# A change to a kernel

A Trainium2 kernel in Tile. Each change is traced through the code before it is run; then its result is given, and at the end why.

## The inputs

The reference program's inputs, by name, type and shape:

~~~text
L0_attn_x: float32 [2, 1024, 256]
L0_attn_Wq: float32 [256, 256]
L0_attn_Wk: float32 [256, 256]
L0_attn_Wv: float32 [256, 256]
L0_attn_Wp: float32 [256, 256]
L0_attn_bp: float32 [256]
L0_ffn_W_fc: float32 [1024, 256]
L0_ffn_W_proj: float32 [256, 1024]
L1_attn_wq_a: float32 [192, 256]
L1_attn_q_a_ln_w: float32 [192]
L1_attn_wq_b: float32 [3072, 192]
L1_attn_wkv_a: float32 [128, 256]
L1_attn_kv_a_ln_w: float32 [64]
L1_attn_wkv_b: float32 [4096, 64]
L1_attn_wo: float32 [256, 2048]
L1_ffn_w1: float32 [704, 256]
L1_ffn_w2: float32 [704, 256]
L1_ffn_w3: float32 [256, 704]
~~~

## The kernel

This version passes the check below. Parts that the changes do not touch are left out, as marked.

~~~python
from contextlib import ExitStack
import concourse.bass as bass
import concourse.tile as tile
from concourse import mybir
from concourse._compat import with_exitstack
from concourse.masks import make_identity
F32 = mybir.dt.float32
BF16 = mybir.dt.bfloat16
AF = mybir.ActivationFunctionType
ALU = mybir.AluOpType
AX = mybir.AxisListType
P = 128
B, S, E = 2, 1024, 256
NT = B * S // P
TB = S // P
KC = E // P
SC = 512
H0, D0 = 16, 16
HID0 = 1024
NH, NOPE, ROPE, VH = 16, 128, 64, 128
LQ, LKV = 192, 64
# ... lines 22 to 29 left out
def two_layers(ctx: ExitStack, tc: tile.TileContext, a: dict, out: bass.AP):
# ... lines 31 to 33 left out
    const = ctx.enter_context(tc.tile_pool(name="const", bufs=1))
    small = ctx.enter_context(tc.tile_pool(name="small", bufs=8))
    main = ctx.enter_context(tc.tile_pool(name="main", bufs=1))
    x_sb = main.tile([P, NT, E], F32, tag="x", name="x_sb")
    for g in range(4):
        nc.sync.dma_start(x_sb[:, 4 * g : 4 * g + 4, :], x_d[:, 4 * g : 4 * g + 4, :])
    ident = const.tile([P, P], F32, tag="ident", name="ident")
    make_identity(nc, ident)
    maskz = const.tile([P, SC], BF16, tag="maskz", name="maskz")
    nc.gpsimd.memset(maskz, 0.0)
    nc.gpsimd.affine_select(
        out=maskz[:, SC - P :], in_=maskz[:, SC - P :], compare_op=ALU.is_ge, fill=MASKED, base=0,
        pattern=[[-1, P]], channel_multiplier=1,
    )
    zeros = const.tile([P, 1], BF16, tag="zeros", name="zeros")
    nc.gpsimd.memset(zeros, 0.0)
    ones = const.tile([P, P], F32, tag="ones", name="ones")
    nc.gpsimd.memset(ones, 1.0)
    eps = {}
    for key, v in (("ln", 1e-5), ("rms0", 1.1920929e-07), ("rms1", 1e-6)):
        eps[key] = const.tile([P, 1], F32, tag=f"eps_{key}", name=f"eps_{key}")
        nc.gpsimd.memset(eps[key], v)
    turn = [0]
    def copy_out(dst, src, scale=None):
        turn[0] += 1
        if turn[0] % 2:
            if scale is None:
                nc.vector.tensor_copy(dst, src)
            else:
                nc.vector.tensor_scalar(dst, src, scale, None, ALU.mult)
        else:
            nc.scalar.activation(dst, src, AF.Copy, scale=1.0 if scale is None else scale)
    def layernorm_T(scratch, xnT, ps_bank):
        mv = scratch.tile([P, NT, 2], F32, tag="ln_mv", name="ln_mv")
        rstd = scratch.tile([P, NT], F32, tag="ln_rstd", name="ln_rstd")
        for g in range(4):
            for n in range(4 * g, 4 * g + 4):
                st = small.tile([P, 6], F32, tag="ln_st", name="ln_st")
                nc.vector.bn_stats(st, x_sb[:, n, :])
                nc.vector.bn_aggr(mv[:, n, :], st)
            r = rstd[:, 4 * g : 4 * g + 4]
            nc.scalar.activation(r, mv[:, 4 * g : 4 * g + 4, 1], AF.Sqrt, bias=eps["ln"])
            nc.vector.reciprocal(r, r)
            for n in range(4 * g, 4 * g + 4, 2):
                pt = ps_bank("t")
                for k in range(2):
                    xn = scratch.tile([P, E], F32, tag="xn", name="xn")
                    nc.vector.tensor_scalar(
                        xn, x_sb[:, n + k, :], mv[:, n + k, 0:1], rstd[:, n + k : n + k + 1],
                        ALU.subtract, ALU.mult,
                    )
                    for kc in range(KC):
                        nc.tensor.transpose(
                            pt[:, (2 * kc + k) * P : (2 * kc + k + 1) * P],
                            xn[:, kc * P : (kc + 1) * P], ident,
                        )
                copy_out(
# ... lines 91 to 121 stand in the diff
        stage = []
        for i in range(3):
            t = l0.tile([P, H0, GC], F32, tag=f"stage{i}", name=f"stage{i}")
            nc.gpsimd.memset(t, 0.0 if i == 0 else 1.0)
            stage.append(t)
        nmx = []
        for k in range(2):
            t = l0.tile([P, TB, P], F32, tag=f"nmx{k}", name=f"nmx{k}")
# ... lines 130 to 203 stand in the diff
                    pt[:, j * P : (j + 1) * P], vT[:, (4 * half + j) * P : (4 * half + j + 1) * P], ident
                )
            nc.scalar.copy(
                values[g][:, 4 * half : 4 * half + 4, :].rearrange("p j d -> p (j d)"), pt
            )
        def quad(t, c, rows=32):
            return t[32 * c : 32 * c + rows]
        MAXIMA = [(3, 0), (2, 0), (1, 0), (0, 0)] + [(i, 0) for i in range(4, 8)] + [
            (i, SC) for i in (7, 6, 5, 4)
        ]
        WEIGHTS = [(0, j) for j in range(4)] + [(1, j) for j in range(8)]
        WIDTH = [512, 384, 256, 128] + [512] * 4 + [512, 384, 256, 128]
# ... lines 216 to 222 stand in the diff
                nc.tensor.matmul(
                    t[:, :w], quad(q, c, D0)[:, i * P : (i + 1) * P], quad(k, c, D0)[:, k0 : k0 + w],
                    start=True, stop=True, tile_position=(32 * c, 0),
                )
                tiles.append(t)
            def reduce():
# ... lines 229 to 235 stand in the diff
                        )
                    else:
# ... lines 238 to 256 stand in the diff
                nc.tensor.matmul(
                    t[:, c % 2, :w], quad(k, c, D0 + 1)[:, j * P : (j + 1) * P],
                    quad(q, c, D0 + 1)[:, at : at + w],
                    start=True, stop=True, tile_position=(32 * c, 0),
                )
            def weights():
                nc.scalar.activation(p[:, pair[0] : pair[0] + 2, :w], t[:, :, :w], AF.Exp)
                if j >= 4 * iq:
                    nc.gpsimd.affine_select(
                        out=p[:, pair[0] : pair[0] + 2, :P], in_=p[:, pair[0] : pair[0] + 2, :P],
                        compare_op=ALU.is_ge, fill=0.0, base=0,
                        pattern=[[0, 2], [1, P]], channel_multiplier=-1,
                    )
            return weights
        def product(g, n, part):
# ... lines 272 to 282 stand in the diff
                    quad(box["o"], c)[:, SC - w + lo : SC - w + hi],
                    values[g][:, j, 32 * c : 32 * c + 32], p[:, c, lo:hi],
# ... lines 285 to 296 stand in the diff
                nc.tensor.transpose(pt[:, i * P : (i + 1) * P], o[:, i * P : (i + 1) * P], ident)
# ... lines 298 to 304 stand in the diff
            )
        def project_out(b, i):
# ... lines 307 to 313 stand in the diff
            def rest():
                po = ps_bank()
                for m in range(2):
                    nc.tensor.matmul(
                        po[:, :E], ctxT[:, m, :], wp[:, m, :], start=(m == 0), stop=(m == 1)
                    )
# ... lines 320 to 418 stand in the diff
        l1t = phase.enter_context(tc.tile_pool(name="l1t", bufs=2))
        big = phase.enter_context(tc.tile_pool(name="big", bufs=3))
        dram = scope.enter_context(tc.tile_pool(name="dram1", bufs=1, space=bass.MemoryType.DRAM))
        ps = phase.enter_context(tc.tile_pool(name="ps", bufs=2, space=bass.MemoryType.PSUM))
        def big_tile(shape, name):
            return big.tile(shape, F32, tag="big", name=name)
        def ps_wide():
            return ps.tile([P, 2 * SC], F32, tag="wide", name="ps_wide")
        def ps_bank(tag):
            return ps.tile([P, SC], F32, tag=tag, name=f"ps_{tag}")
        wa = l1t.tile([P, KC, LQ + LKV + ROPE], F32, tag="wa", name="wa", bufs=1)
        nc.sync.dma_start(wa, a["wa"])
        w1 = l1t.tile([P, KC, HID1P], F32, tag="w1", name="w1", bufs=1)
        nc.scalar.dma_start(w1, a["w1"])
        w2 = l1t.tile([P, KC, HID1P], F32, tag="w2", name="w2", bufs=1)
        nc.gpsimd.dma_start(w2, a["w2"])
        w3 = l1t.tile([P, HC1, E], F32, tag="w3", name="w3", bufs=1)
        nc.scalar.dma_start(w3, a["w3"])
        cosk = l1t.tile([P, TB, 32], F32, tag="cosk", name="cosk", bufs=1)
        nc.sync.dma_start(cosk, a["cosk"])
        sink = l1t.tile([P, TB, 32], F32, tag="sink", name="sink", bufs=1)
        nc.sync.dma_start(sink, a["sink"])
        lnq = l1t.tile([RC, 2], F32, tag="lnq", name="lnq", bufs=1)
        nc.sync.dma_start(lnq, a["lnq"])
        lnkv = l1t.tile([P, LKV], F32, tag="lnkv", name="lnkv", bufs=1)
        nc.sync.dma_start(lnkv, a["lnkv"])
        wpe = l1.tile([RC, 2, NPAIR, P], F32, tag="wpe", name="wpe")
        nc.gpsimd.dma_start(wpe, a["wpe"])
        xnT = main.tile([P, KC, B * S], F32, tag="xnT", name="xnT1")
        layernorm_T(l1t, xnT, ps_bank)
        qa = l1t.tile([P, NT, LQ], F32, tag="qa", name="qa", bufs=1)
        ckv = l1t.tile([P, NT, LKV + ROPE], F32, tag="ckv", name="ckv", bufs=1)
        ssq = l1t.tile([P, NT], F32, tag="ssq", name="ssq", bufs=1)
        ssk = l1t.tile([P, NT], F32, tag="ssk", name="ssk", bufs=1)
        for n in range(NT):
            pa = ps_bank("o")
            for kc in range(KC):
                nc.tensor.matmul(
                    pa[:, : LQ + LKV + ROPE], xnT[:, kc, n * P : (n + 1) * P], wa[:, kc, :],
                    start=(kc == 0), stop=(kc == KC - 1),
                )
            nc.vector.tensor_copy(qa[:, n, :], pa[:, :LQ])
            nc.vector.tensor_copy(ckv[:, n, :], pa[:, LQ : LQ + LKV + ROPE])
            jq = l1t.tile([P, LQ], F32, tag="sg", name="jq")
            nc.scalar.activation(jq, pa[:, :LQ], AF.Square, accum_out=ssq[:, n : n + 1])
            jk = l1t.tile([P, LKV], F32, tag="sg", name="jk")
            nc.scalar.activation(jk, pa[:, LQ : LQ + LKV], AF.Square, accum_out=ssk[:, n : n + 1])
        for ss, width in ((ssq, LQ), (ssk, LKV)):
            nc.scalar.activation(ss, ss, AF.Sqrt, bias=eps["rms1"], scale=1.0 / width)
            nc.vector.reciprocal(ss, ss)
        nc.vector.tensor_scalar(ssq, ssq, QK_SCALE, None, ALU.mult)
        def ternary1(w, key):
            n = w.shape[1]
            tot = small.tile([P, 1], F32, tag="tot", name="tot")
            nc.vector.tensor_reduce(tot, w, AX.X, ALU.add, apply_absolute_value=True)
            pt = ps_bank("t")
            nc.tensor.matmul(pt[:, 0:1], ones, tot, start=True, stop=True)
            th = small.tile([P, 2], F32, tag="th", name="th")
            nc.vector.tensor_scalar(
                th[:, 0:1], pt[:, 0:1], 1.0 / (HID1 * E), 1e-8, ALU.mult, ALU.add
            )
            nc.vector.tensor_scalar(th[:, 1:2], th[:, 0:1], -0.5, None, ALU.mult)
            nc.vector.tensor_scalar(th[:, 0:1], th[:, 0:1], 0.5, None, ALU.mult)
            neg = big_tile([P, n], f"neg_{key}")
            nc.gpsimd.tensor_scalar(neg, w, th[:, 1:2], None, ALU.is_lt)
            nc.vector.scalar_tensor_tensor(w, w, th[:, 0:1], neg, ALU.is_gt, ALU.subtract)
# ... lines 485 to 487 left out
        x1 = dram.tile([B * S, E], F32, tag="x1", name="x1")
        x1_d = x1.rearrange("(n p) e -> p n e", p=P)
        for n in range(B * S // SC):
            hid = big_tile([P, HC1, SC], f"hid_{n}")
            for hc in range(HC1):
                pw = ps_wide()
                for i, w in enumerate((w1, w2)):
                    for kc in range(KC):
                        nc.tensor.matmul(
                            pw[:, i * SC : (i + 1) * SC], w[:, kc, hc * P : (hc + 1) * P],
                            xnT[:, kc, n * SC : (n + 1) * SC],
                            start=(kc == 0), stop=(kc == KC - 1),
                        )
                sg = l1t.tile([P, SC], F32, tag="sg", name="sg")
                nc.scalar.activation(sg, pw[:, :SC], AF.Sigmoid)
                nc.vector.tensor_tensor(hid[:, hc, :], sg, pw[:, SC:], ALU.mult)
            for t in range(4):
                po = ps_bank("o")
                for hc in range(HC1):
                    nc.tensor.matmul(
                        po[:, :E], hid[:, hc, t * P : (t + 1) * P], w3[:, hc, :],
                        start=(hc == 0), stop=(hc == HC1 - 1),
                    )
                xt = x_sb[:, 4 * n + t, :]
                nc.vector.tensor_tensor(xt, xt, po[:, :E], ALU.add)
            nc.sync.dma_start(x1_d[:, 4 * n : 4 * n + 4, :], x_sb[:, 4 * n : 4 * n + 4, :])
        qnT = main.tile([RC, 2, B * S], F32, tag="xnT", name="qnT")
        for n in range(NT):
            nc.gpsimd.tensor_scalar(qa[:, n, :], qa[:, n, :], ssq[:, n : n + 1], None, ALU.mult)
        for n in range(0, NT, 4):
            for c in range(2):
                pt = ps_bank("t")
                for k in range(4):
                    nc.tensor.transpose(
                        pt[:RC, k * P : (k + 1) * P], qa[:, n + k, c * RC : (c + 1) * RC], ident
                    )
                nc.vector.tensor_scalar(
                    qnT[:, c, n * P : (n + 4) * P], pt[:RC, :], lnq[:, c : c + 1], None, ALU.mult
                )
        kv = l1t.tile([P, NT, LKV], F32, tag="kv", name="kv", bufs=1)
        for n in range(NT):
            nc.vector.scalar_tensor_tensor(
                kv[:, n, :], ckv[:, n, 0:LKV], ssk[:, n : n + 1], lnkv, ALU.mult, ALU.mult
# ... lines 531 to 533 left out
        for b in range(B):
            n0, n1 = b * TB, (b + 1) * TB
            even, odd = pe[:, n0:n1, :, 0], pe[:, n0:n1, :, 1]
            r = [l1t.tile([P, TB, 32], F32, tag=f"rk{i}", name=f"rk{i}", bufs=1) for i in range(4)]
            nc.gpsimd.tensor_tensor(r[0], even, cosk, ALU.mult)
            nc.gpsimd.tensor_tensor(r[1], odd, sink, ALU.mult)
            nc.gpsimd.tensor_tensor(r[2], odd, cosk, ALU.mult)
            nc.gpsimd.tensor_tensor(r[3], even, sink, ALU.mult)
            nc.gpsimd.tensor_tensor(ckv[:, n0:n1, LKV : LKV + 32], r[0], r[1], ALU.subtract)
            nc.gpsimd.tensor_tensor(ckv[:, n0:n1, LKV + 32 :], r[2], r[3], ALU.add)
        kT = l1.tile([P, B * S], F32, tag="kT", name="kT")
        for n in range(0, NT, 4):
            pt = ps_bank("t")
            for k in range(4):
                nc.tensor.transpose(pt[:, k * P : (k + 1) * P], ckv[:, n + k, :], ident)
# ... lines 549 to 558 left out
        for p in range(NPAIR):
# ... lines 560 to 562 left out
            ):
                t[key] = l1t.tile(shape, F32, tag=key, name=key)
                nc.sync.dma_start(t[key], a[key][:, 2 * p : 2 * p + 2, :])
            pm = ps_bank("t")
            for c in range(2):
                for hh in range(2):
                    at = c * P + hh * LKV
# ... lines 570 to 574 left out
            pv = ps_bank("t")
# ... lines 576 to 582 left out
        att = scope.enter_context(tc.tile_pool(name="att1", bufs=2))
# ... lines 584 to 590 left out
        def query_half(b, i, g):
            tok = slice((b * TB + i) * P, (b * TB + i + 1) * P)
            box = {}
            def begin():
                if g == 0:
                    qc[b, i] = att.tile([P, 2, 2, QP, P], F32, tag="qc", name="qc")
                    for key in ("cosq", "sinq"):
                        box[key] = att.tile([P, P], F32, tag=key, name=key)
                        nc.sync.dma_start(box[key], a[key][:, i * P : (i + 1) * P])
                    qc[b, i, "trig"] = box
                box.update(qc[b, i, "trig"])
            def project(key, w):
                def f(r):
                    if r == 0:
                        box[key] = bank("t")
                    for c in range(2):
                        nc.tensor.matmul(
                            box[key][:, r * P : (r + 1) * P], w[:, c, QP * g + r, :], qnT[:, c, tok],
                            start=(c == 0), stop=(c == 1),
                        )
                return [lambda r=r: f(r) for r in range(QP)]
            def rotate():
                pw = box["pe"]
# ... lines 614 to 620 left out
                for hh in range(2):
                    for x in range(2):
                        at = 64 * x + 32 * hh
# ... lines 624 to 643 left out
        def scores(s, h, n0):
            w = P * (s.i + 1)
            n1 = min(n0 + SC, w)
            if n0 == 0:
                s.p = att.tile([P, S], F32, tag="p", name="p", bufs=4)
                s.nmax = None
            sc = bank("s")
            nc.tensor.matmul(
                sc[:, : n1 - n0], qc[s.b, s.i][:, s.g, h // QP, h % QP, :],
                kT[:, s.b * S + n0 : s.b * S + n1], start=True, stop=True,
            )
            nmax = small.tile([P, 1], F32, tag="nmax", name="nmax")
            mask = maskz[:, SC - (n1 - n0) :] if n1 == w else zeros.to_broadcast([P, n1 - n0])
            nc.vector.tensor_tensor_reduce(
                s.p[:, n0:n1], sc[:, : n1 - n0], mask, -1.0, 3.0e38 if n0 == 0 else s.nmax,
                ALU.add, ALU.min, nmax,
            )
            s.nmax = nmax
            if n1 == w:
                p, rsum = s.p, s.rsum[:, h : h + 1]
                nc.scalar.activation(
                    p[:, :w], p[:, :w], AF.Exp, bias=nmax, scale=-1.0, accum_out=rsum
                )
# ... lines 667 to 676 left out
        def inverse_T(s):
            pr = bank("t")
# ... lines 679 to 684 left out
        def product(s, sb):
            if sb == 0:
                s.o = ps.tile([P, 4, SC], F32, tag="o", name="ps_o", bufs=1)
            for hh in range(2):
                for c in range(4):
                    nc.tensor.matmul(
                        s.o[64 * hh : 64 * hh + 64, c, : QP * 32],
                        vrep[32 * c : 32 * c + 32, s.b * 32 + sb, :],
                        s.pT[32 * c : 32 * c + 32, sb, QP * hh : QP * hh + QP, :],
                        start=(sb == 0), stop=(sb == s.nsb - 1), tile_position=(32 * c, 64 * hh),
                    )
# ... lines 696 to 702 left out
        def output(s0, s1):
            n = s0.b * TB + s0.i
            box = {}
            def f(r):
                if r == 0:
                    box["o"] = bank("t")
                    box["x"] = att.tile([P, E], F32, tag="xin", name="xin")
                    nc.sync.dma_start(box["x"], x1_d[:, n, :])
                nc.tensor.matmul(
                    box["o"][:, :E], (s0, s1)[r // QP].xT[:, r % QP, :], wvo[:, r, :],
                    start=(r == 0), stop=(r == NPAIR - 1),
                )
            def done():
# ... lines 716 to 718 left out
        with tc.manual_schedule():
            for g in range(2):
                begin, pe_, rot, lat, copy = query_half(*blocks[0], g)
# ... lines 722 to 731 left out
            for at in range(len(steps) + 2):
# ... lines 733 to 735 left out
                if s is not None and s.g == 0:
                    nxt = blocks[at // 2 + 1] if at // 2 + 1 < len(blocks) else None
                if prev is not None:
                    late[1].append(lambda: inverse(prev))
                if s is not None and nxt is not None:
                    begin, pe_, rot, lat, copy = query_half(*nxt, s.g)
# ... lines 742 to 745 left out
                if older is not None and older.g == 1:
                    ops, done = output(oldest, older)
# ... lines 748 to 768 left out
def _layout(i):
# ... lines 770 to 774 left out
    for key in ("q", "k", "v"):
        a[f"w{key}"] = rows_first(i[f"L0_attn_W{key}"].T)
    a["wp"] = rows_first(i["L0_attn_Wp"].T)
    a["bp"] = np.tile(i["L0_attn_bp"], (P, 1))
# ... lines 779 to 781 left out
    wb = i["L1_attn_wq_b"].reshape(NH, NOPE + ROPE, LQ)
# ... lines 783 to 792 left out
    for key in ("w1", "w2"):
# ... lines 794 to 821 left out
~~~

## The check

Each version is built for the chip and then run in the instruction-level simulator with its race detector on. The run must end, and the outputs must be finite and agree with the reference within bounds. A version can fail by a data race, a semaphore race, a deadlock, NaN or inf, wrong values, a read of memory that it has not written, or a refusal by the build. The simulator fills memory that was never written with NaN and refuses most reads of bytes that still belong to an earlier tile. Tile gives a tile its slot at its first write; tiles of one tag take their slots in the order in which the code first writes them, while other ready work may be reordered; a deadlock over slots is found when the kernel is built. The race detector takes semaphore waits and drains, with what follows from them, as order. Queue order serves between TensorE's matmuls and transposes, except in the row-tile case below; on another engine it does not order a compute instruction's write after an earlier compute instruction's read, whatever the distance. It also counts as data races, when nothing orders them, two engines on one PSUM bank and 32-partition quadrant, reads included; two matmuls from different row tiles of one tiling mode into one bank and quadrant; and two Pool instructions in which different Q7 cores both read or both write the same 16 partitions, the cores being counted from each operand's start partition. A wait on an engine's compute instruction covers its earlier compute instructions. Most reads of SBUF or PSUM bytes last written under another tensor's name are refused, padding included.

## Change 1, to the kernel above

~~~diff
--- before.py
+++ after.py
@@ -91,31 +91,30 @@
                     xnT[:, :, n * P : (n + 2) * P], pt.rearrange("p (c t) -> p c t", c=KC)
                 )
     with ExitStack() as scope:
-        w0 = scope.enter_context(tc.tile_pool(name="w0", bufs=1))
+        l0 = scope.enter_context(tc.tile_pool(name="l0", bufs=1))
+        l0t = scope.enter_context(tc.tile_pool(name="l0t", bufs=2))
         ps0 = scope.enter_context(tc.tile_pool(name="ps0", bufs=1, space=bass.MemoryType.PSUM))
-        phase = ExitStack()
-        l0 = phase.enter_context(tc.tile_pool(name="l0", bufs=1))
-        dram = phase.enter_context(tc.tile_pool(name="dram0", bufs=1, space=bass.MemoryType.DRAM))
-        first = ExitStack()
-        l0t = first.enter_context(tc.tile_pool(name="l0a", bufs=2))
+        dram = scope.enter_context(tc.tile_pool(name="dram0", bufs=1, space=bass.MemoryType.DRAM))
         NG = 4 * B
         GC = 4 * D0
         def ps_pair():
             return ps0.tile([P, 2, SC], F32, tag="s", name="ps_s", bufs=2)
-        def ps_bank(_=None):
+        def ps_bank():
             return ps0.tile([P, SC], F32, tag="m", name="ps_m", bufs=3)
+        def temp(name):
+            return l0t.tile([P, SC], F32, tag="temp", name=name, bufs=6)
         wqkv = l0.tile([P, 3, KC, E], F32, tag="wqkv", name="wqkv")
-        for i, key in enumerate(("wq", "wk", "wv")):
+        for i, key in ((1, "wk"), (0, "wq"), (2, "wv")):
             nc.scalar.dma_start(wqkv[:, i], a[key])
-        wp = w0.tile([P, KC, E], F32, tag="wp", name="wp")
+        wfc = l0.tile([P, KC, HID0], F32, tag="wfc", name="wfc")
+        nc.gpsimd.dma_start(wfc, a["wfc"])
+        wpr = l0.tile([P, HID0 // P, E], F32, tag="wpr", name="wpr")
+        nc.gpsimd.dma_start(wpr, a["wpr"])
+        wp = l0.tile([P, KC, E], F32, tag="wp", name="wp")
         nc.gpsimd.dma_start(wp, a["wp"])
-        bp = w0.tile([P, E], F32, tag="bp", name="bp")
+        bp = l0.tile([P, E], F32, tag="bp", name="bp")
         nc.gpsimd.dma_start(bp, a["bp"])
-        wfc = w0.tile([P, KC, HID0], F32, tag="wfc", name="wfc")
-        nc.gpsimd.dma_start(wfc, a["wfc"])
-        wpr = w0.tile([P, HID0 // P, E], F32, tag="wpr", name="wpr")
-        nc.gpsimd.dma_start(wpr, a["wpr"])
-        half1 = w0.tile([P, P], BF16, tag="half1", name="half1")
+        half1 = l0.tile([P, P], BF16, tag="half1", name="half1")
         nc.gpsimd.memset(half1, 0.0)
         nc.gpsimd.memset(half1[0:64, 0:64], 1.0)
         nc.gpsimd.memset(half1[64:128, 64:128], 1.0)
@@ -130,74 +129,99 @@
             nc.gpsimd.memset(t, 0.0)
             nmx.append(t)
         xnT = main.tile([P, KC, B * S], F32, tag="xnT", name="xnT0")
-        layernorm_T(l0t, xnT, ps_bank)
-        for n in range(NT):
-            nc.gpsimd.tensor_tensor(x_sb[:, n, :], x_sb[:, n, :], bp, ALU.add)
+        mv = l0.tile([P, NT, 2], F32, tag="ln_mv", name="ln_mv")
+        rstd = l0.tile([P, NT], F32, tag="ln_rstd", name="ln_rstd")
+        def ln_stats(g):
+            for n in range(4 * g, 4 * g + 4):
+                st = small.tile([P, 6], F32, tag="ln_st", name="ln_st")
+                nc.vector.bn_stats(st, x_sb[:, n, :])
+                nc.vector.bn_aggr(mv[:, n, :], st)
+            r = rstd[:, 4 * g : 4 * g + 4]
+            nc.scalar.activation(r, mv[:, 4 * g : 4 * g + 4, 1], AF.Sqrt, bias=eps["ln"])
+        def ln_rstd(g):
+            r = rstd[:, 4 * g : 4 * g + 4]
+            nc.vector.reciprocal(r, r)
+        def ln_turn(n):
+            pt = ps_bank()
+            for k in range(2):
+                xn = l0t.tile([P, E], F32, tag="xn", name="xn", bufs=3)
+                nc.vector.tensor_scalar(
+                    xn, x_sb[:, n + k, :], mv[:, n + k, 0:1], rstd[:, n + k : n + k + 1],
+                    ALU.subtract, ALU.mult,
+                )
+                for kc in range(KC):
+                    nc.tensor.transpose(
+                        pt[:, (2 * kc + k) * P : (2 * kc + k + 1) * P],
+                        xn[:, kc * P : (kc + 1) * P], ident,
+                    )
+            nc.scalar.copy(xnT[:, :, n * P : (n + 2) * P], pt.rearrange("p (c t) -> p c t", c=KC))
         def ternary(w):
-            n = w.shape[1]
-            wb = l0t.tile([P, n], BF16, tag="q_wb", name="q_wb")
-            nc.scalar.copy(wb, w)
-            ab = l0t.tile([P, n], BF16, tag="q_ab", name="q_ab")
-            nc.scalar.activation(ab, wb, AF.Abs)
-            tot = ps_bank()
-            nc.tensor.matmul(tot[:, :n], half1, ab, start=True, stop=True)
-            sc = l0t.tile([P, n], BF16, tag="q_sc", name="q_sc")
-            nc.vector.tensor_scalar(sc, tot[:, :n], 1.0 / 64, 1e-8, ALU.mult, ALU.max)
-            th = l0t.tile([P, n], F32, tag="q_th", name="q_th")
-            nc.gpsimd.tensor_scalar(th, sc, 0.5 + 1.0 / 512, None, ALU.mult)
-            pos = l0t.tile([P, n], F32, tag="q_pos", name="q_pos")
-            nc.vector.tensor_tensor(pos, wb, th, ALU.is_gt)
-            neg = l0t.tile([P, n], F32, tag="q_neg", name="q_neg")
-            nc.vector.scalar_tensor_tensor(neg, th, -1.0, wb, ALU.mult, ALU.is_gt)
-            nc.gpsimd.tensor_tensor(pos, pos, neg, ALU.subtract)
-            nc.gpsimd.tensor_tensor(pos, pos, sc, ALU.mult)
-            nc.gpsimd.tensor_tensor(pos, pos, w, ALU.subtract)
-            nc.gpsimd.tensor_tensor(w, w, pos, ALU.add)
-        rows = {}
-        def project(b, i, m):
-            proj = l0.tile([P, S], F32, tag="proj", name=f"proj{i}_{b}_{m}", bufs=3)
-            pw = ps_pair()
-            for n in range(2):
-                at = b * S + n * SC
+            t = {}
+            def begin():
+                t["wb"] = l0t.tile([P, SC], BF16, tag="q_wb", name="q_wb", bufs=1)
+                nc.scalar.copy(t["wb"], w)
+                t["ab"] = l0t.tile([P, SC], BF16, tag="q_ab", name="q_ab", bufs=1)
+                nc.scalar.activation(t["ab"], t["wb"], AF.Abs)
+            def scale():
+                tot = ps_bank()
+                nc.tensor.matmul(tot, half1, t["ab"], start=True, stop=True)
+                t["sc"] = l0t.tile([P, SC], BF16, tag="q_sc", name="q_sc", bufs=1)
+                nc.vector.tensor_scalar(t["sc"], tot, 1.0 / 64, 1e-8, ALU.mult, ALU.max)
+                t["th"] = temp("q_th")
+                nc.gpsimd.tensor_scalar(t["th"], t["sc"], 0.5 + 1.0 / 512, None, ALU.mult)
+            def pick():
+                pos = temp("q_pos")
+                nc.vector.tensor_tensor(pos, t["wb"], t["th"], ALU.is_gt)
+                neg = temp("q_neg")
+                nc.vector.scalar_tensor_tensor(neg, t["th"], -1.0, t["wb"], ALU.mult, ALU.is_gt)
+                nc.gpsimd.tensor_tensor(pos, pos, neg, ALU.subtract)
+                nc.gpsimd.tensor_tensor(pos, pos, t["sc"], ALU.mult)
+                nc.gpsimd.tensor_tensor(pos, pos, w, ALU.subtract)
+                nc.gpsimd.tensor_tensor(w, w, pos, ALU.add)
+            return begin, scale, pick
+        rows, pend = {}, {}
+        def project(b, i, m, n=None):
+            if (b, i, m) not in pend:
+                pend[b, i, m] = ps_pair()
+            pw = pend[b, i, m]
+            for k in range(2) if n is None else (n,):
+                at = b * S + k * SC
                 for kc in range(KC):
                     nc.tensor.matmul(
-                        pw[:, n, :], wqkv[:, i, kc, m * P : (m + 1) * P],
+                        pw[:, k, :], wqkv[:, i, kc, m * P : (m + 1) * P],
                         xnT[:, kc, at : at + SC], start=(kc == 0), stop=(kc == KC - 1),
                     )
-            copy_out(proj, pw.rearrange("p n s -> p (n s)"), 0.25 if i == 0 else None)
+        def project_done(b, i, m):
+            pw = pend.pop((b, i, m)).rearrange("p n s -> p (n s)")
+            proj = l0t.tile([P, S], F32, tag="four", name=f"proj{i}_{b}_{m}", bufs=4)
+            if m:
+                nc.scalar.activation(proj, pw, AF.Copy, scale=0.25 if i == 0 else 1.0)
+            elif i == 0:
+                nc.vector.tensor_scalar(proj, pw, 0.25, None, ALU.mult)
+            else:
+                nc.vector.tensor_copy(proj, pw)
             if m == 0:
                 rows[b, i] = dram.tile([2 * P, S], F32, tag=f"rows{b}{i}", name=f"rows{b}{i}")
             nc.sync.dma_start(rows[b, i][m * P : (m + 1) * P, :], proj)
-        for i in (1, 0, 2):
-            for m in range(2):
-                project(0, i, m)
-        for c in range(KC):
-            for h in range(2):
-                ternary(wfc[:, c, h * SC : (h + 1) * SC])
-        for c in range(4):
-            ternary(wpr[:, 2 * c : 2 * c + 2, :].rearrange("p c e -> p (c e)"))
-        first.close()
-        l0t = phase.enter_context(tc.tile_pool(name="l0t", bufs=2))
         heads, values = {}, {}
-        def gather(g):
+        def gather(g, i):
             b, h4 = divmod(g, 4)
-            got = []
-            for i in (1, 0, 2):
-                st = stage[i]
-                src = rows[b, i].rearrange("(j d) t -> d j t", d=D0)
-                for c in range(4):
-                    at = 256 * c + GC * h4
-                    nc.sync.dma_start(st[32 * c : 32 * c + D0], src[:, :, at : at + GC])
-                t = l0t.tile([P, S], F32, tag=f"head{i}", name=f"head{i}_{g}", bufs=2 if i == 2 else 3)
-                (nc.vector if g == 0 and i < 2 else nc.gpsimd).tensor_copy(
-                    t.rearrange("p (t j) -> p t j", j=H0), st.rearrange("p j t -> p t j")
-                )
-                got.append(t)
-            heads[g] = got
+            st = stage[i]
+            src = rows[b, i].rearrange("(j d) t -> d j t", d=D0)
+            for c in range(4):
+                at = 256 * c + GC * h4
+                nc.sync.dma_start(st[32 * c : 32 * c + D0], src[:, :, at : at + GC])
+            t = l0t.tile([P, S], F32, tag=f"head{i}", name=f"head{i}_{g}", bufs=1 if i == 2 else 3)
+            to, fro = t.rearrange("p (t j) -> p t j", j=H0), st.rearrange("p j t -> p t j")
+            if g == 0 and i == 1:
+                nc.vector.tensor_copy(to, fro)
+            else:
+                nc.gpsimd.tensor_copy(to, fro)
+            heads[g, i] = t
         def turn_values(g, half):
             if half == 0:
                 values[g] = l0t.tile([P, TB, P], F32, tag="v", name=f"v_{g}")
-            vT = heads[g][2]
+            vT = heads[g, 2]
             pt = ps_bank()
             for j in range(4):
                 nc.tensor.transpose(
@@ -216,7 +240,7 @@
         def maxima(g, n, pair):
             i, k0 = MAXIMA[n]
             w = WIDTH[n]
-            k, q, _ = heads[g]
+            k, q = heads[g, 1], heads[g, 0]
             tiles = []
             for c in pair:
                 t = ps_bank()
@@ -229,7 +253,7 @@
                 for c, t in zip(pair, tiles):
                     dst = nmx[g % 2][:, i, 32 * c + D0 : 32 * c + D0 + 1]
                     if k0 + w == (i + 1) * P:
-                        junk = l0t.tile([P, SC], F32, tag="junk", name="junk")
+                        junk = temp("junk")
                         nc.vector.tensor_tensor_reduce(
                             junk[:, :w], t[:, :w], maskz[:, SC - w :], -1.0, dst if k0 else 3.0e38,
                             ALU.add, ALU.min, dst,
@@ -238,19 +262,20 @@
                         nc.vector.tensor_reduce(dst, t[:, :w], AX.X, ALU.max, negate=True)
             return reduce
         def finish(g, half):
-            q = heads[g][1][:, half * SC : (half + 1) * SC]
+            q = heads[g, 0][:, half * SC : (half + 1) * SC]
             pt = ps_bank()
             for i in range(4):
                 nc.tensor.transpose(pt[:, i * P : (i + 1) * P], nmx[g % 2][:, 4 * half + i, :], ident)
             nc.vector.tensor_tensor(q, q, pt, ALU.add)
-        held, box, ctx_n = {}, {}, {}
+        held, box = {}, {}
+        ctx_n = l0.tile([P, TB, E], F32, tag="ctx_n", name="ctx_n")
         def scores(g, n, pair):
             iq, j = WEIGHTS[n]
-            k, q, _ = heads[g]
+            k, q = heads[g, 1], heads[g, 0]
             w = WIDTH[n]
             at = (4 * iq + 4) * P - w
             if (g, n) not in held:
-                held[g, n] = l0t.tile([P, 4, SC], F32, tag="p", name="p", bufs=4)
+                held[g, n] = l0t.tile([P, 4, SC], F32, tag="p", name="p", bufs=3)
             p = held[g, n]
             t = ps_pair()
             for c in pair:
@@ -272,11 +297,11 @@
             iq, j = WEIGHTS[n]
             w = WIDTH[n]
             cut = w // 2 if w > 256 and j else w
-            lo, hi = ((0, cut), (cut, w))[part]
+            lo, hi = {0: (0, cut), 1: (cut, w), None: (0, w)}[part]
             if lo == hi:
                 return
             p = held[g, n]
-            if j == 0 and part == 0:
+            if j == 0 and lo == 0:
                 box["o"] = ps0.tile([P, SC], F32, tag="o", name="ps_o")
             for c in range(4):
                 nc.tensor.matmul(
@@ -285,12 +310,10 @@
                     start=(j == 0), stop=(j == 4 * iq + 3), tile_position=(0, 32 * c),
                 )
         def take(g, iq):
-            box["oT", g, iq] = l0t.tile([P, SC], F32, tag="oT", name="oT")
+            box["oT", g, iq] = temp("oT")
             nc.scalar.copy(box["oT", g, iq], box["o"])
         def close(g, iq):
             b, h4 = divmod(g, 4)
-            if iq == 0 and h4 == 0:
-                ctx_n[b] = l0.tile([P, TB, E], F32, tag=f"ctx_n{b}", name=f"ctx_n{b}")
             o = box.pop(("oT", g, iq))
             pt = ps_bank()
             for i in range(4):
@@ -298,7 +321,7 @@
             got = pt.rearrange("p (i c r) -> p i c r", i=4, c=4)
             rinv = l0t.tile([P, 4, 4], F32, tag="rinv0", name="rinv0")
             nc.vector.reciprocal(rinv, got[:, :, :, D0])
-            to = ctx_n[b][:, 4 * iq : 4 * iq + 4, :].rearrange("p i (c h d) -> p i c h d", c=4, h=4)
+            to = ctx_n[:, 4 * iq : 4 * iq + 4, :].rearrange("p i (c h d) -> p i c h d", c=4, h=4)
             nc.vector.tensor_tensor(
                 to[:, :, :, h4, :], got[:, :, :, :D0],
                 rinv.unsqueeze(3).to_broadcast([P, 4, 4, D0]), ALU.mult,
@@ -307,7 +330,7 @@
             pt = ps_bank()
             for m in range(2):
                 nc.tensor.transpose(
-                    pt[:, m * P : (m + 1) * P], ctx_n[b][:, i, m * P : (m + 1) * P], ident
+                    pt[:, m * P : (m + 1) * P], ctx_n[:, i, m * P : (m + 1) * P], ident
                 )
             ctxT = l0t.tile([P, 2, P], F32, tag="ctxT", name="ctxT")
             nc.scalar.copy(ctxT.rearrange("p m t -> p (m t)"), pt[:, : 2 * P])
@@ -320,99 +343,175 @@
                 xt = x_sb[:, b * TB + i, :]
                 nc.vector.tensor_tensor(xt, xt, po[:, :E], ALU.add)
             return rest
+        NH0 = HID0 // P
+        def ffn(n):
+            f = {}
+            def up(hc):
+                if hc == 0:
+                    f["acc"] = l0t.tile([P, SC], F32, tag="acc", name="acc")
+                if hc % 2 == 0:
+                    f["h", hc // 2] = l0t.tile([P, 2, SC], F32, tag="four", name="hT", bufs=4)
+                ph = ps_bank()
+                for kc in range(KC):
+                    nc.tensor.matmul(
+                        ph, wfc[:, kc, hc * P : (hc + 1) * P], xnT[:, kc, n * SC : (n + 1) * SC],
+                        start=(kc == 0), stop=(kc == KC - 1),
+                    )
+                h = f["h", hc // 2][:, hc % 2, :]
+                nc.vector.scalar_tensor_tensor(h, ph, 0.0, ph, ALU.max, ALU.mult)
+                if hc == 0:
+                    nc.gpsimd.tensor_tensor(f["acc"], h, h, ALU.mult)
+                else:
+                    sq = temp("sq")
+                    nc.gpsimd.tensor_tensor(sq, h, h, ALU.mult)
+                    nc.gpsimd.tensor_tensor(f["acc"], f["acc"], sq, ALU.add)
+            def stat():
+                pr = ps_bank()
+                for t in range(4):
+                    nc.tensor.matmul(
+                        pr[:, t : t + 1], f["acc"][:, t * P : (t + 1) * P], ones[:, 0:1],
+                        start=True, stop=True,
+                    )
+                f["rn"] = small.tile([P, 4], F32, tag="rn", name="rn")
+                nc.scalar.activation(f["rn"], pr[:, 0:4], AF.Sqrt, bias=eps["rms0"], scale=1.0 / HID0)
+                nc.vector.reciprocal(f["rn"], f["rn"])
+            def down(t):
+                po = ps_bank()
+                for hc in range(NH0):
+                    nc.tensor.matmul(
+                        po[:, :E], f["h", hc // 2][:, hc % 2, t * P : (t + 1) * P], wpr[:, hc, :],
+                        start=(hc == 0), stop=(hc == NH0 - 1),
+                    )
+                if t == 0:
+                    stat()
+                xt = x_sb[:, 4 * n + t, :]
+                nc.vector.scalar_tensor_tensor(
+                    xt, po[:, :E], f["rn"][:, t : t + 1], xt, ALU.mult, ALU.add
+                )
+            return [(1.7, lambda hc=hc: up(hc)) for hc in range(NH0)] + [
+                (3.4, lambda t=t: down(t)) for t in range(4)
+            ]
+        fill = [x for n in range(B * S // SC) for x in ffn(n)]
+        weight_steps = []
+        for w in [wfc[:, c, h * SC : (h + 1) * SC] for h in range(2) for c in range(KC)] + [
+            wpr[:, 2 * c : 2 * c + 2, :].rearrange("p c e -> p (c e)") for c in range(4)
+        ]:
+            weight_steps += ternary(w)
         with tc.manual_schedule():
-            gather(0)
-            gather(1)
-            rest = None
+            ln_stats(0)
+            ln_stats(1)
+            ln_rstd(0)
+            ln_turn(0)
+            ln_turn(2)
+            project(0, 1, 0, 0)
+            project(0, 1, 1, 0)
+            ln_rstd(1)
+            ln_turn(4)
+            ln_turn(6)
+            for m in range(2):
+                project(0, 1, m, 1)
+                project_done(0, 1, m)
+            for m in range(2):
+                project(0, 0, m)
+                project_done(0, 0, m)
+            gather(0, 1)
+            gather(0, 0)
+            ln_stats(2)
+            ln_stats(3)
+            ln_rstd(2)
+            ln_turn(8)
+            ln_turn(10)
+            for m in range(2):
+                project(0, 2, m)
+                project_done(0, 2, m)
+            gather(0, 2)
+            ln_rstd(3)
+            ln_turn(12)
+            ln_turn(14)
+            gather(1, 1)
+            gather(1, 0)
+            todo = [(1, i, m) for i in (1, 0, 2) for m in range(2)]
+            for k in todo[:2]:
+                project(*k)
+                project_done(*k)
+            rest, credit = None, 0.0
             for g in range(-1, NG + 1):
+                this, nxt = 0 <= g < NG, g + 1 < NG
                 for n in range(12 if g < NG else 2):
-                    this, nxt = 0 <= g < NG, g + 1 < NG
-                    todo = []
-                    for a_, b_ in (((0, 1), (2, 3)), ((2, 3), (0, 1))):
-                        after = []
-                        if nxt:
-                            after.append(maxima(g + 1, n, a_))
+                    k = 12 * g + n - 2
+                    pv = (lambda part: product(k // 12, k % 12, part)) if 0 <= k < 12 * NG else None
+                    more = False
+                    if this:
+                        credit += 1.25 * (0.5 + WIDTH[n] / 768)
+                        more = bool(fill) and credit > 0.5 * fill[0][0]
+                    if g == -1:
+                        for pair in ((0, 1), (2, 3)):
+                            maxima(0, n, pair)()
+                    elif nxt:
+                        for part, (a_, b_) in enumerate((((0, 1), (2, 3)), ((2, 3), (0, 1)))):
+                            after = [maxima(g + 1, n, a_), scores(g, n, b_)]
+                            for f in after:
+                                f()
+                            if pv and not more:
+                                pv(part)
+                            elif pv and part == 0:
+                                pv(None)
+                    else:
                         if this:
-                            after.append(scores(g, n, b_))
-                        for f in after:
-                            f()
-                        k = 12 * g + n - 2
-                        if 0 <= k < 12 * NG:
-                            product(k // 12, k % 12, a_[0] // 2)
-                            if a_[0] and k % 12 in (3, 11):
-                                take(k // 12, (k % 12) // 8)
-                    if n == 0 and 0 <= g and g + 2 < NG:
-                        gather(g + 2)
-                    if g == -1 and n % 2 == 0:
-                        project(1, (1, 0, 2)[n // 4], n // 2 % 2)
-                    if nxt and n == 6:
-                        finish(g + 1, 0)
-                    if this and n == 1:
-                        finish(g, 1)
-                    if (nxt or g == -1) and n in (8, 10):
-                        turn_values(g + 1, (n - 8) // 2)
-                    if this and n == 6:
-                        close(g, 0)
-                    if n == 1 and g > 0:
-                        done = g - 1
-                    if n == 2 and 0 < g < NG:
-                        close(g - 1, 1)
+                            after = [scores(g, n, pair) for pair in ((2, 3), (0, 1))]
+                            for f in after:
+                                f()
+                        pv(None)
+                    if k >= 0 and k % 12 in (3, 11):
+                        take(k // 12, (k % 12) // 8)
+                    if more:
+                        cost, f = fill.pop(0)
+                        credit -= cost
+                        f()
                     if rest is not None:
                         rest()
                         rest = None
-                    if 4 <= g < 8 and n in (4, 9):
-                        at = 2 * (g - 4) + (n == 9)
+                    if g == -1:
+                        if n % 2 == 0 and len(todo) > 2:
+                            k_ = todo.pop(2)
+                            project(*k_)
+                            project_done(*k_)
+                        for t in range(NT * n // 12, NT * (n + 1) // 12):
+                            nc.gpsimd.tensor_tensor(x_sb[:, t, :], x_sb[:, t, :], bp, ALU.add)
+                    if g <= 0:
+                        weight_steps.pop(0)()
+                    if this and n == 0 and g + 2 < NG:
+                        gather(g + 2, 1)
+                        gather(g + 2, 0)
+                    if this and n == 1:
+                        finish(g, 1)
+                    if nxt and n == 6:
+                        finish(g + 1, 0)
+                    if nxt and n in (8, 10):
+                        turn_values(g + 1, (n - 8) // 2)
+                    if n == 11 and g + 2 < NG:
+                        gather(g + 2, 2)
+                    if this and n == 6:
+                        close(g, 0)
+                    if 0 < g < NG and n == 2:
+                        close(g - 1, 1)
+                    if g == 4 and n in (3, 4, 5, 7, 8, 9, 10):
+                        at = {3: 0, 4: 1, 5: 2, 7: 4, 8: 5, 9: 6, 10: 7}[n]
                         rest = project_out(0, at)
+                        if n == 5:
+                            rest()
+                            rest = project_out(0, 3)
             close(NG - 1, 1)
             for i in range(TB):
                 f = project_out(B - 1, i)
                 if rest is not None:
                     rest()
                 rest = f
+                if fill:
+                    fill.pop(0)[1]()
             rest()
-        phase.close()
-        l0t = scope.enter_context(tc.tile_pool(name="ffn0", bufs=2))
-        NH0 = HID0 // P
-        for n in range(B * S // SC):
-            hT = l0t.tile([P, NH0, SC], F32, tag="hT", name=f"hT_{n}")
-            pm = ps0.tile([P, SC], F32, tag="o", name="ps_o")
-            for hc in range(NH0):
-                ph = ps_bank()
-                for kc in range(KC):
-                    nc.tensor.matmul(
-                        ph, wfc[:, kc, hc * P : (hc + 1) * P], xnT[:, kc, n * SC : (n + 1) * SC],
-                        start=(kc == 0), stop=(kc == KC - 1),
-                    )
-                r = l0t.tile([P, SC], F32, tag="relu", name="relu")
-                nc.scalar.activation(r, ph, AF.Relu)
-                nc.vector.tensor_tensor(hT[:, hc, :], r, r, ALU.mult)
-                sq = l0t.tile([P, SC], F32, tag="sq", name="sq")
-                nc.gpsimd.tensor_tensor(sq, hT[:, hc, :], hT[:, hc, :], ALU.mult)
-                nc.tensor.matmul(
-                    pm[0:1, :], ones[:, 0:1], sq, start=(hc == 0), stop=(hc == NH0 - 1)
-                )
-            row = l0t.tile([1, SC], F32, tag="row", name="row")
-            nc.vector.tensor_copy(row, pm[0:1, :])
-            pr = ps_bank()
-            for t in range(4):
-                nc.tensor.matmul(
-                    pr[:, t : t + 1], row[:, t * P : (t + 1) * P], ones[0:1, 0:1],
-                    start=True, stop=True,
-                )
-            rn = l0t.tile([P, 4], F32, tag="rn", name="rn")
-            nc.scalar.activation(rn, pr[:, 0:4], AF.Sqrt, bias=eps["rms0"], scale=1.0 / HID0)
-            nc.vector.reciprocal(rn, rn)
-            for t in range(4):
-                po = ps_pair()[:, 0, :]
-                for hc in range(NH0):
-                    nc.tensor.matmul(
-                        po[:, :E], hT[:, hc, t * P : (t + 1) * P], wpr[:, hc, :],
-                        start=(hc == 0), stop=(hc == NH0 - 1),
-                    )
-                xt = x_sb[:, 4 * n + t, :]
-                nc.vector.scalar_tensor_tensor(
-                    xt, po[:, :E], rn[:, t : t + 1], xt, ALU.mult, ALU.add
-                )
+            while fill:
+                fill.pop(0)[1]()
     with ExitStack() as scope:
         l1 = scope.enter_context(tc.tile_pool(name="l1", bufs=1))
         phase = ExitStack()
~~~

### Trace

1. The diff, hunk by hunk.
 - Pools: `w0` and `l0a` go, and so does the exit stack `phase`; `l0` (1), `l0t` (2), `ps0` and `dram0` live for the whole layer. `temp` is a tag with 6 slots of 2 KiB.
 - Weight loads are reordered: `wk`, `wq`, `wv`, then `wfc`, `wpr`, `wp`, `bp`.
 - LayerNorm is split into `ln_stats`, `ln_rstd`, `ln_turn`. `ternary` becomes three closures. `project` is split by column half, with `pend`.
 - `gather` works per i; `head2` has 1 slot; `proj` shares tag `four` (4) with `hT`.
 - `junk`, `oT`, `sq`, `q_*` use `temp`; `p` drops from 4 to 3 slots; `ctx_n` is one tile for both batches.
 - `product` accepts part `None`.
 - `ffn` closures fill the attention loop: `h` straight from PSUM, squares summed in `acc`, `stat`, `down`.
 - A new schedule replaces the old loop; the old FFN block goes.

2. PSUM space. Tag `s` is 2 slots of 2 banks, `m` is 3 banks, `o` is 1: 8 banks. `pend` holds (0,1,0) and (0,1,1) at once, exactly the two `s` slots, while `ln_turn(4)` and `ln_turn(6)` take `m`. `project_done(0,1,0)` precedes `project(0,0,0)`, so a slot is free by then. Closed.

3. SBUF. `const` is about 2.2 KiB and `main` 32. `l0`: 6+8+8+2+1+0.25+12+8+8, about 53.5. `l0t`: temp 12, xn 3, q_* 3, four 16, heads 12+12+4, v 8, p 24, ctxT 2, acc 4, about 100. The total is near 189 KiB, against about 208 usable. Closed.

4. Are three `p` slots enough? At step n, `scores(g,n,...)` writes p(n), while `product` for n-2 follows and n-1 waits. Three are live; p(n-3) was last read at step n-1. Across g, step 0 multiplies k=10 of the previous g and step 1 multiplies k=11. The last step, g=8, n=1, gives k=95. It closes.

5. Can `product` with `None` lose a region? `{..., None: (0, w)}[part]` covers both halves. For j=0, cut=w, so part 1 returns and `lo == 0` allocates `o` once. `take` follows both parts of k=3 or 11, before k=4 or the next group's k=0 asks for the single `o` slot. Closed.

6. One `ctx_n`: does batch 1 overwrite unread batch 0 data? `close(3,1)` writes tiles 4..7 at g=4, n=2. `project_out(0,0..3)` is issued at n=3,4,5,5, and its transposes come before `close(4,0)` at n=6. Tiles 4..7 are read at n=7..10, before `close(4,1)` at g=5, n=2. Each read precedes its overwrite in code order, so the dependency tracker orders the pair. Closed.

7. Heads. `gather(g+2,1)` and `gather(g+2,0)` at n=0 make three live heads for three slots; g-1 was last scored at its n=11. `gather(g+2,2)` at n=11 follows `turn_values(g+1)` at n=8 and 10, so one `head2` slot serves. At g=-1 it gathers g=1 after g=0 has been turned. Closed.

8. Does FFN read weights before they are ternary? There are (4+4)*3 = 24 steps, one per trip of g=-1 and g=0. The first 12 cover all of `wfc`, ending at g=-1, n=11; `up` starts at g=0. `wpr` ends at g=0, n=11. Credit over one g is 1.25*(6 + 4608/768) = 15. Eight ups cost 13.6, leaving 1.4, below the 1.7 needed by `down(0)`. So `down(0)` falls in g=1. Closed.

9. Tag `four`: the last `proj` is issued at g=-1, n=6. One FFN group needs four `hT` tiles; the next group's first `hT` write follows `down(3)` of the previous one. Closed.

10. Tag `temp`: `oT` is taken at n=1 and read by `close` at n=2. Between lie up to one `sq`, four `junk` and another `sq`, seven tiles for six slots if `oT` is counted. Does this cycle? A strict rotation would give the seventh tile `oT`'s slot before its reader. The scheduler allocates from a free pool, and each `junk` has had its last access, so a free slot exists besides `oT`'s. Closed on the free-pool rule, with some residue.

11. Init and arithmetic: `acc` is first written at hc=0 by Pool with `h*h`, then added to. `ones[:, 0:1]` is a K=128 moving operand giving column sums per token. `stat()` runs within t=0, before `f["rn"]` is read. `x_sb` gets `bp` after all `ln_turn` calls. The FFN reads only `xnT`, so its addition commutes with attention's. Closed.

12. Operand legality of the new instructions. `gpsimd` ones touch `h`, `sq`, `acc`, `x_sb`, `bp`, all SBUF. `down` uses one PSUM input, `po`, with `xt` in SBUF. The remaining one is in `up`:
 `nc.vector.scalar_tensor_tensor(h, ph, 0.0, ph, ALU.max, ALU.mult)`, with `ph = ps_bank()`.
 Here in0 and in1 are both tensor inputs and both in PSUM. Is that allowed? The Trainium skill's PSUM page says a VectorE instruction may take at most one tensor input from PSUM; with two, the second is read as zeros and the chip reports no error. Being the same tensor twice is not among the exceptions, which are pointer scalars and the two match pairs. The removed code went through `nc.scalar.activation(r, ph, AF.Relu)` into SBUF and multiplied `r` by `r`, so it had no such operand. Every `up` carries the form, 32 in all.

13. Consequence. If the build applies the rule, it refuses at this instruction. If it lets it through and the second input is modelled as zeros, `h` = max(ph,0)*0 = 0, `acc` = 0, and `rn` = 1/sqrt(1.19e-7), which is finite. The FFN term vanishes and the output is finite but wrong. If neither the build nor the simulator models the rule, the squares are right and nothing else traced here fails.

14. Weighing. Slots, schedule, weights and `ctx_n` close. The one fault found is the pair of PSUM inputs in `up`, present on every schedule. A build refusal would come before anything runs, so refusal is the leading forecast; wrong values from a lost FFN is second.

Verdict before the run: the build refuses it (chance of passing: 14 in 100).

### Result

The version was refused by the build.

~~~text
AssertionError: scalar_tensor_tensor: in0 and in1 cannot both be in PSUM; an instruction reads at most one non-scalar input from PSUM (copy one to SBUF first)
  line 918, in kernel: two_layers(tc, args, out)
  line 470, in two_layers: f()
  line 391, in <lambda>: return [(1.7, lambda hc=hc: up(hc)) for hc in range(NH0)] + [
  line 361, in up: nc.vector.scalar_tensor_tensor(h, ph, 0.0, ph, ALU.max, ALU.mult)
~~~

## Trying a fix

Step 12 found this fault. The message refuses `scalar_tensor_tensor` because `in0` and `in1` are both in PSUM: at line 361, in `up`, both are `ph`. One operand must leave PSUM first, and `h` can hold the rectified value without another tile.

~~~diff
--- before.py
+++ after.py
@@ -359,5 +359,6 @@
                     )
                 h = f["h", hc // 2][:, hc % 2, :]
-                nc.vector.scalar_tensor_tensor(h, ph, 0.0, ph, ALU.max, ALU.mult)
+                nc.scalar.activation(h, ph, AF.Relu)
+                nc.vector.tensor_tensor(h, h, h, ALU.mult)
                 if hc == 0:
                     nc.gpsimd.tensor_tensor(f["acc"], h, h, ALU.mult)
~~~

ScalarE reads the only PSUM operand and writes `h`; VectorE then squares `h` within SBUF, element on element, before Pool and TensorE read it. No tile, slot or space is added, and `ph` is released after one read. The values are the removed code's relu squared. The remaining risk is a slot deadlock or race in the new schedule that the refusal hid; the printed counts for `temp`, `four`, `p` and the PSUM tags close. Chance of passing: 83 in 100.

The patched version passed the check.

The pass confirms that `up` now builds and that the outputs agree with the reference; the patched version was not run on a chip. The patch cures the fault: `h` is rectified out of PSUM and squared in SBUF. It gives up the single fused instruction, since VectorE now waits for a ScalarE activation in each `up`. A VectorE maximum into `h` before the square would be another mend.

## Why change 1 failed

The deciding rule is that a VectorE instruction takes at most one tensor input from PSUM; the build enforces it, and the Trainium skill's PSUM page states it. The scalar 0.0 is an immediate and does not count, while one tile named twice is two inputs. Before the change, ScalarE's Relu was the only reader of `ph`, and VectorE squared its SBUF output.

On a chip. The build refuses this version, so no program exists and nothing reaches a chip.

The trace in hindsight. The forecast was right. Step 12 decided it, by checking the operands of each new instruction and quoting the skill's limit on PSUM inputs. The credit sum of 15 per g in step 8, with eight ups at 13.6 and 1.4 left below 1.7, recounts correctly, as do the 32 `up` calls.

Step 10 leaned on the free-pool rule and kept a doubt about six `temp` slots. The patched version keeps the same `temp` tiles and the same six slots and passes, so no deadlock over them arises at that count. The verdicts of steps 2 to 9 and 11 are borne out by the same version, which keeps the lines they rest on. Step 1 is false in one detail that changes no verdict: it says that the `q_*` tiles use `temp`, but only `q_th`, `q_pos` and `q_neg` do; `q_wb`, `q_ab` and `q_sc` have tags of their own, as step 3 counts them. The branch of step 13 in which the FFN term vanishes was not run.

To carry over. In any VectorE instruction, count the tensor inputs that lie in PSUM, the same tile named twice included: at most one is allowed. Immediates and pointer scalars do not count, nor do the inputs of the two match pairs named in step 12. A rewrite that fuses an activation and a product on a matmul result is one place where a second such input slips in.
